# A change to a kernel

A Trainium2 kernel in raw Bass. Each change is traced through the code before it is run; then its result is given, and at the end why.

## The inputs

From the reference program:

~~~python
kernel_name = 'mk_adaln_d2_jaxref_r8_26f376'
~~~

The reference program's inputs, by name, type and shape:

~~~text
L0_attn_x: float32 [16, 256, 128]
L0_attn_Wq: float32 [128, 128]
L0_attn_Wk: float32 [128, 128]
L0_attn_Wv: float32 [128, 128]
L0_attn_Wo: float32 [128, 128]
L0_attn_gn_weight: float32 [128]
L0_attn_gn_bias: float32 [128]
L0_ffn_gate_w: float32 [128, 8]
L0_ffn_w1: float32 [8, 128, 512]
L0_ffn_w2: float32 [8, 512, 128]
L0_c: float32 [16, 128]
L0_wmod: float32 [128, 768]
L1_attn_W_in: float32 [552, 128]
L1_attn_W_dt: float32 [256, 8]
L1_attn_b_dt: float32 [256]
L1_attn_A_log: float32 [256, 16]
L1_attn_D: float32 [256]
L1_attn_conv_w: float32 [256, 1, 4]
L1_attn_conv_b: float32 [256]
L1_attn_W_out: float32 [128, 256]
L1_attn_ln_g: float32 [128]
L1_attn_ln_b: float32 [128]
L1_ffn_rms_weight: float32 [128]
L1_ffn_gate_w: float32 [8, 128]
L1_ffn_w1: float32 [8, 448, 128]
L1_ffn_w2: float32 [8, 128, 448]
L1_ffn_w3: float32 [8, 448, 128]
L1_c: float32 [16, 128]
L1_wmod: float32 [128, 768]
~~~

## The kernel

This version passes the check below. Parts that the changes do not touch are left out, as marked.

~~~python
from contextlib import ExitStack
import numpy as np
import concourse.bass as bass
from concourse import mybir
F32 = mybir.dt.float32
BF16 = mybir.dt.bfloat16
U32 = mybir.dt.uint32
ALU = mybir.AluOpType
ACT = mybir.ActivationFunctionType
AX = mybir.AxisListType.X
P = 128
B, L, D = 16, 256, 128
NCH = L // P
PAIRS = B // 2
# ... lines 15 to 18 left out
DI, NST, KCONV, RDT = 256, 16, 4, 8
NH = DI // P
# ... lines 21 to 27 left out
C_DEC, C_MASK, C_INVT, C_TRI, C_BLK, C_AVG, C_ID = 0, 1594, 128, 256, 384, 512, 1024
C_PAR, C_IOTA, C_IOTA8, C_REP = 1152, 1154, 1218, 1226
C_T72, C_I128, C_VAL, C_PAD, C_END = 1258, 1330, 1458, 1522, 2618
# ... lines 31 to 41 left out
    same = p[:, None] // DH == p[None, :] // DH
# ... lines 43 to 57 left out
def ticker(eng, sem, per_round=0):
    n = [0]
    def tick(ins):
        ins.then_inc(sem, 1)
        n[0] += 1
    def settle(rnd=0):
        eng.wait_ge(sem, rnd * per_round + n[0])
    def ends():
        assert n[0] == per_round, (sem, n[0], per_round)
    return tick, settle, ends
def pause(eng, passed):
    eng.sem_inc(passed, 1)
def semaphores(nc, ctx, prefix=""):
    taken = []
    def clear():
        nc.clear_and_free_semaphores(taken)
        nc.all_engine_barrier()
    def sem(n):
        taken.append(nc.alloc_semaphore(name=prefix + n))
        return taken[-1]
    ctx.callback(clear)
    return sem
# ... lines 80 to 84 left out
def setup_phase(nc, d, m, ps):
    with ExitStack() as ctx:
        sem = semaphores(nc, ctx)
        def sb(n, s, dt=F32):
            return ctx.enter_context(nc.sbuf_tensor(n, s, dt))
        cT = sb("cT", [P, 2, B])
        wmod = sb("wmod", [P, 2, 6 * D])
# ... lines 92 to 140 stand in the diff
            tick(dve.memset(m.eps[:, 3:4], -SMALL_E))
# ... lines 142 to 168 stand in the diff
        def sb(n, s, dt=F32):
            return ctx.enter_context(nc.sbuf_tensor(n, s, dt))
# ... lines 171 to 189 left out
        gate = sb("gate", [P, B, D])
# ... lines 191 to 202 left out
        S = {n: sem("a1_" + n) for n in names}
        ident = m.const[:, C_ID:C_ID + P]
        block = ctx.enter_context(nc.Block())
        bT, bP, bQ, bY, bM = ps[0], ps[1], ps[2], ps[3], ps[4]
# ... lines 207 to 209 left out
        def rounds(eng, body):
# ... lines 211 to 216 left out
            for i in range(PAIRS, PAIRS + STAGES - 1):
                body(*stage(i), i % 2)
        def later(n):
            return not (isinstance(n, int) and n == 0)
# ... lines 221 to 228 stand in the diff
            def layer_moments(n):
                dve.wait_ge(S["l_st"], Q * n + Q)
                if later(n):
# ... lines 232 to 248 left out
            def keys_on(n):
                dve.wait_ge(S["kt_ps"], n + 1)
                dve.tensor_tensor(kt0[:], bQ[:, 0:2 * D].rearrange("p (s d) -> p s d", s=2),
                                  m.const[:, C_INVT:C_INVT + D].unsqueeze(1).broadcast_to([P, 2, D]), ALU.mult)\
                    .then_inc(S["kt0"], 1)
            def state_blocks(n):
                dve.wait_ge(S["state_ps"], n + 1)
                dve.tensor_tensor(state[:], bQ[:, 0:2 * D].rearrange("p (s d) -> p s d", s=2),
# ... lines 257 to 262 stand in the diff
                    dve.tensor_tensor(prob[:, k, j].rearrange("p (c a) t -> p c (a t)", c=NCH),
                                      bS[i % 3][:, :].rearrange("p (c t) -> p c t", c=NCH),
                                      m.const[:, C_MASK + 2 * j * P:C_MASK + (2 * j + 2) * P].unsqueeze(1).broadcast_to(
                                          [P, NCH, 2 * P]), ALU.mult).then_inc(S["sc_sb"], 1)
            def group_statistics(n):
                dve.wait_ge(S["y_ps"], n + 1)
                pause(dve, S["v_passed"])
                for k in range(2):
                    dve.bn_stats(gst[:, k, :], bY[:, k * L:(k + 1) * L]).then_inc(S["g_st"], 1)
# ... lines 272 to 281 left out
            def group_variance(n):
                dve.wait_ge(S["g_own"], 3 * n + 1)
                dve.tensor_tensor(gm2[:], gm[:, :, 0], gm[:, :, 0], ALU.mult).then_inc(S["g_own"], 1)
                dve.wait_ge(S["g_own"], 3 * n + 2)
                dve.tensor_tensor(gvar[:], gm[:, :, 1], gm2[:], ALU.subtract).then_inc(S["g_own"], 1)
# ... lines 287 to 292 stand in the diff
                dve.tensor_scalar(gsc[:], gr[:], m.gn[:, 0:1], None, ALU.mult).then_inc(S["g_sc"], 1)
                dve.wait_ge(S["g_sc"], n + 1)
                dve.tensor_tensor(gbi[:], gm[:, :, 0], gsc[:], ALU.mult).then_inc(S["g_aff"], 1)
# ... lines 296 to 301 stand in the diff
                for k in range(2):
                    dve.tensor_tensor(att[:, 2 * k:2 * k + 2, :],
                                      bY[:, k * L:(k + 1) * L].rearrange("p (c d) -> p c d", c=2),
                                      gate[:, bass.ds(2 * n + k, 1), :].broadcast_to([P, NCH, D]), ALU.mult)\
                        .then_inc(S["att"], 1)
                dve.wait_ge(S["att"], 2 * n + 2)
                xs = m.x_res[:, bass.ds(n * Q, Q), :]
                dve.tensor_tensor(xs, att[:], xs, ALU.add).then_inc(S["x_new"], 1)
# ... lines 310 to 325 left out
            def softmax_shift(n):
                own, settle, _ = ticker(dve, S["rt_own"], 3)
# ... lines 328 to 343 left out
            def body(n0, n1, n2, n3, n4, odd):
# ... lines 345 to 384 left out
                if n3 is not None:
                    second_shift(n3)
            rounds(dve, body)
# ... lines 388 to 397 stand in the diff
                pool.tensor_scalar(m.dskip[:, h, :], ident, m.bcol[:, h, 2:3], 1.0, ALU.mult, ALU.mult)\
                    .then_inc(S["w_own"], 1)
            pool.tensor_copy(m.spread[:], m.const[:, C_REP + NST:C_REP + 2 * NST].unsqueeze(2).broadcast_to(
                [P, NST, P])).then_inc(S["w_own"], 1)
            pool.wait_ge(S["w_own"], NH + 2)
            pool.memset(m.spread[32:64], 0.0).then_inc(S["w_own"], 1)
            pool.wait_ge(S["w_own"], NH + 3)
            pool.wait_ge(S["w_prep"], 1)
            pool.tensor_scalar(m.aneg[:], m.aneg[:], -1.0, 1.0, ALU.mult, ALU.mult).then_inc(S["w_own"], 1)
            pool.wait_ge(S["w_own"], NH + 4)
# ... lines 408 to 411 left out
            pool.sem_inc(S["kept"], 1)
            rounds(pool, body)
            pool.wait_ge(S["kept"], PAIRS + 1)
# ... lines 415 to 422 stand in the diff
                for q in range(Q):
                    act.activation(xb[:, q, :], m.x_res[:, n * Q + q, :], ACT.Identity, bias=xshift[:, q:q + 1],
# ... lines 425 to 485 left out
            def body(n0, n1, n2, n3, n4, odd):
# ... lines 487 to 504 left out
                    normalise(n0)
                if n3 is not None:
# ... lines 507 to 512 stand in the diff
            flat = lambda t: t.rearrange("p s t -> p (s t)")
# ... lines 514 to 526 left out
            def scores(n, w, first, end):
# ... lines 528 to 530 left out
                for i in range(first, end):
# ... lines 532 to 534 left out
                    rows = slice(32 * j, 32 * j + 32)
# ... lines 536 to 552 left out
            def keys(n):
                pe.matmul(bP[:, :], m.wk, flat(hT[:]), start=True, stop=True).then_inc(S["k_ps"], 1)
# ... lines 555 to 565 left out
            def turn_again(n, n1):
# ... lines 567 to 569 left out
                for q in range(Q):
# ... lines 571 to 576 stand in the diff
                    mm = pe.matmul(bY[:, q * D:(q + 1) * D], yf[:, q * P:(q + 1) * P], m.wo, start=True, stop=True)
                mm.then_inc(S["out_ps"], 1)
            def logits(n, n3):
                pe.wait_ge(S["h2"], 2 * n + 2)
                if n3 is not None:
                    pe.wait_ge(S["g_own"], 3 * n3 + 1)
# ... lines 583 to 636 left out
def route_phase(nc, d, m, ps):
    with ExitStack() as ctx:
        sem = semaphores(nc, ctx)
        def sb(n, s, dt=F32):
            return ctx.enter_context(nc.sbuf_tensor(n, s, dt))
# ... lines 642 to 647 left out
        s_in, s_own, s_out, s_back = sem("rt_in"), sem("rt_own"), sem("rt_out"), sem("rt_back")
        ident = m.const[:, C_ID:C_ID + P]
# ... lines 650 to 660 left out
        def _(dve):
            tick, settle, _ = ticker(dve, s_own)
# ... lines 663 to 682 left out
def gather_phase(nc, d, m, ps):
    with ExitStack() as ctx:
        new = semaphores(nc, ctx, "")
        def sem(n):
            return [new(f"{n}{k}") for k in range(2)]
        def sb(n, s, dt=F32):
            return ctx.enter_context(nc.sbuf_tensor(n, s, dt))
# ... lines 690 to 730 left out
def expert_phase(nc, d, m, ps):
    N = B * CAP // 2
    with ExitStack() as ctx:
        sem = semaphores(nc, ctx)
        def sb(n, s, dt=F32):
            return ctx.enter_context(nc.sbuf_tensor(n, s, dt))
# ... lines 737 to 792 left out
def combine_phase(nc, d, m, ps):
    with ExitStack() as ctx:
        sem = semaphores(nc, ctx)
        def sb(n, s, dt=F32):
            return ctx.enter_context(nc.sbuf_tensor(n, s, dt))
# ... lines 798 to 802 left out
        gate = sb("gate2", [P, B, D])
        out = sb("moe0", [P, 2, NCH, D])
        names = "hot pick yst pickT_ps pickT y_ps ysl prod".split()
        S = {n: [sem(f"c_{n}{k}") for k in range(2)] for n in names}
        s_gate, s_out, s_sum = (sem("c_" + n) for n in ("gate", "out_ps", "sum"))
        ident = m.const[:, C_ID:C_ID + P]
# ... lines 809 to 907 left out
SCAN_J = NST // 2
# ... lines 909 to 914 stand in the diff
        def sb(n, s, dt=F32):
            return ctx.enter_context(nc.sbuf_tensor("s_" + n, s, dt))
        stats, mv = sb("stats", [P, TILES, 6]), sb("mv", [P, TILES, 2])
        lnv, rstd, shift = (sb(n, [P, TILES]) for n in ("lnv", "rstd", "shift"))
        ostats, omv = sb("ostats", [P, NCH, 6]), sb("omv", [P, NCH, 2])
        olnv, orstd, oshift = (sb(n, [P, NCH]) for n in ("olnv", "orstd", "oshift"))
# ... lines 921 to 925 left out
        low = sb("low", [P, L])
# ... lines 927 to 932 left out
        BT = sb("BT", [P, 2, NCH, NST])
        bc = sb("bc", [P, 2, L], BF16)
        r1 = sb("r1", [P, L])
        dA = sb("dA", [P, RING, NH, 2, L])
# ... lines 937 to 942 stand in the diff
        oh, og = sb("oh", [P, NCH, D]), sb("og", [P, NCH, D])
# ... lines 944 to 950 stand in the diff
        CONV_B = 0
# ... lines 952 to 960 left out
        def _(dve):
# ... lines 962 to 987 left out
            def finish(step, b, k):
                if step == 0:
                    dve.wait_ge(S["y_part"], 8 * b + 8)
                    dve.wait_ge(S["z_ready"], b + 1)
                    dve.tensor_tensor(yz[:], bY[:, :].rearrange("p (c d) -> p c d", c=NCH), z[:, k], ALU.mult)\
                        .then_inc(S["yz"], 1)
                if step == 2:
                    dve.wait_ge(S["out_ps"], b + 1)
                    pause(dve, S["v_passed"])
                    for c in range(NCH):
                        dve.bn_stats(ostats[:, c, :], bZ[:, c * D:(c + 1) * D]).then_inc(S["ostats"], 1)
                    dve.wait_ge(S["ostats"], 2 * b + 2)
                    pause(dve, S["v_passed"])
                    for c in range(NCH):
                        dve.bn_aggr(omv[:, c, :], ostats[:, c, :]).then_inc(S["ost"], 1)
                if step == 3:
                    dve.wait_ge(S["ors"], b + 1)
                    dve.wait_ge(S["ost"], 2 * b + 2)
                    dve.scalar_tensor_tensor(oshift[:], omv[:, :, 0], -1.0, orstd[:], ALU.mult, ALU.mult)\
                        .then_inc(S["oshift"], 1)
            def recur(b, j):
# ... lines 1009 to 1014 stand in the diff
                dve.wait_ge(S["scanned"], 8 * b + j + 1)
# ... lines 1016 to 1032 stand in the diff
                dve.wait_ge(S["done"], B + 1)
            lesser(0)
            sequences(dve, body, last)
        @block.scalar
        def _(act):
            act.preload_act_table_set(EXPLN)
            def rstds(i, first, end):
# ... lines 1040 to 1042 left out
                act.activation(rstd[:, first:end], lnv[:, first:end], ACT.Exp, scale=-0.5).then_inc(S["rs"], 1)
            def prepare(step, b, k):
# ... lines 1045 to 1051 left out
                if step == 0.5:
                    act.wait_ge(S["xT"], b + 1)
                    if not (isinstance(b, int) and b <= 1):
                        act.wait_ge(S["hres"], b - 1)
                    act.activation(hT[:, k, BACK:], bX[:, 0:L], ACT.Identity, bias=m.modT[:, 1, 0, bass.ds(b, 1)],
# ... lines 1057 to 1062 stand in the diff
                                   ACT.Copy).then_inc(S["BT"], 1)
                    act.activation(bc[:, k, :], bX[:, 0:L], ACT.Copy).then_inc(S["hi"], 1)
                if step == 2:
# ... lines 1066 to 1070 left out
                    act.activation(e[:], soft[:], ACT.Exp, scale=-1.0).then_inc(S["e_ready"], 1)
# ... lines 1072 to 1076 left out
                if step == 4:
                    act.wait_ge(S["xs_ps"], b + 1)
# ... lines 1079 to 1089 left out
            def finish(step, b, k):
                if step == 0:
                    act.wait_ge(S["yzT_ps"], b + 1)
                    act.activation(yzT[:], bZ[:, :].rearrange("p (h t) -> p h t", h=NH), ACT.Copy)\
                       .then_inc(S["yzT"], 1)
                if step == 2:
                    act.wait_ge(S["ost"], 2 * b + 2)
                    act.activation(olnv[:], omv[:, :, 1], ACT.Ln, bias=m.eps[:, 0:1]).then_inc(S["oln"], 1)
                    act.wait_ge(S["oln"], b + 1)
                    act.activation(orstd[:], olnv[:], ACT.Exp, scale=-0.5).then_inc(S["ors"], 1)
                if step == 3:
                    act.wait_ge(S["oshift"], b + 1)
                    act.wait_ge(S["og"], 2 * b + 2)
                    for c in range(NCH):
                        act.activation(oh[:, c, :], bZ[:, c * D:(c + 1) * D], ACT.Identity, bias=oshift[:, c:c + 1],
                                       scale=orstd[:, c:c + 1]).then_inc(S["o_read"], 1)
            def decays(b, k, j, free):
                if j == 0:
                    act.wait_ge(S["dt_ready"], b + 1)
                if free:
                    act.wait_ge(S["scanned"], 8 * b + j - RING + 1)
                for h in range(NH):
                    for n in range(2):
                        ins = act.activation(dA[:, j % RING, h, n, 1:], dt[:, k, h, 1:], ACT.Exp,
                                             scale=m.aneg[:, h, 2 * j + n:2 * j + n + 1])
# ... lines 1115 to 1132 stand in the diff
            rstds(0, 0, NCH)
            act.wait_ge(S["shift"], 1)
            for j in (0, 0.5, 1, 2, 3, 4, 5):
                prepare(j, 0, 0)
# ... lines 1137 to 1144 left out
        def _(sp):
# ... lines 1146 to 1158 stand in the diff
                pause(pool, S["p_passed"])
                pool.tensor_copy(bc[64:128, k, :], r1[64:128, :]).then_inc(S["mid"], 1)
                pool.wait_ge(S["mid"], b + 1)
                pool.tensor_tensor(bc[96:128, k, :], r1[96:128, :], bc[96:128, k, :], ALU.subtract)\
                    .then_inc(S["bc_parts"], 1)
                pool.wait_ge(S["bc_parts"], b + 1)
                pause(pool, S["p_passed"])
            def cubic(b):
# ... lines 1167 to 1170 left out
                pool.tensor_scalar(cub[:], sq[:], SQ_C, 1.0, ALU.add, ALU.mult).then_inc(S["cub"], 1)
# ... lines 1172 to 1180 left out
            def keep(b, k):
                pool.wait_ge(S["h"], b + 1)
                if not (isinstance(b, int) and b <= 1):
                    pool.wait_ge(S["out_ps"], b - 1)
                pause(pool, S["p_passed"])
                pool.tensor_copy(hres[:, k, :], hT[:, k, BACK:]).then_inc(S["hres"], 1)
# ... lines 1187 to 1190 left out
            def residual(b):
                pool.wait_ge(S["o_read"], 2 * b + 2)
                pool.wait_ge(S["done"], b + 1)
                pool.tensor_tensor(og[:], oh[:], gate[:, 0, bass.ds(b, 1), :].broadcast_to([P, NCH, D]), ALU.mult)\
                    .then_inc(S["og"], 1)
                pool.wait_ge(S["og"], 2 * b + 3)
                pool.tensor_tensor(og[:], og[:], gate[:, 1, bass.ds(b, 1), :].broadcast_to([P, NCH, D]), ALU.add)\
                    .then_inc(S["og"], 1)
                pool.wait_ge(S["og"], 2 * b + 4)
                pause(pool, S["p_passed"])
                xs = m.x_res[:, bass.ds(b * NCH, NCH), :]
                pool.tensor_tensor(xs, xs, og[:], ALU.add).then_inc(S["done"], 1)
            def inputs(b, k, j, free):
# ... lines 1204 to 1209 left out
                for c in range(NCH):
                    for n in range(2):
# ... lines 1212 to 1237 stand in the diff
            cubic(0)
            steps(0, 0)
# ... lines 1240 to 1244 left out
        def _(pe):
            def prepare(step, b, k):
# ... lines 1247 to 1261 left out
                if step == 2:
                    pe.wait_ge(S["low"], b + 1)
                    pe.wait_ge(S["hi"], b + 1)
                    pe.wait_ge(S["BT"], b + 1)
                    for h in range(NH):
# ... lines 1267 to 1280 stand in the diff
                    for c in range(NCH):
                        mm = pe.matmul(bZ[:, c * DI:(c + 1) * DI], hT[:, k, BACK + c * P:BACK + (c + 1) * P],
                                       m.w_in[:, DI:2 * DI], start=True, stop=True)
# ... lines 1284 to 1292 left out
            def finish(step, b, k, more):
                if step == 0:
                    pe.wait_ge(S["yz"], b + 1)
                    pe.wait_ge(S["z_ready"], b + 2 if more else b + 1)
                    for h in range(NH):
                        for c in range(NCH):
                            mm = pe.transpose(bZ[:, h * L + c * P:h * L + (c + 1) * P], yz[:, c, h * P:(h + 1) * P],
                                              ident)
                    mm.then_inc(S["yzT_ps"], 1)
                if step == 1:
                    pe.wait_ge(S["yzT"], b + 1)
                    pe.wait_ge(S["hres"], b + 1)
                    for c in range(NCH):
                        o = bZ[:, c * D:(c + 1) * D]
                        for h in range(NH):
                            pe.matmul(o, yzT[:, h, c * P:(c + 1) * P], m.w_outT[:, h, :], start=(h == 0), stop=False)
                        mm = pe.matmul(o, hres[:, k, c * P:(c + 1) * P], ident, start=False, stop=True)
                    mm.then_inc(S["out_ps"], 1)
            def C_rows(b, k, j, first):
                if j == 0:
                    pe.wait_ge(S["bc_parts"], b + 1)
# ... lines 1314 to 1320 stand in the diff
            def turn_inputs(b, k, j, first):
                pe.wait_ge(S["dbuT"], 8 * b + j + 1)
                if not (first and j < 2):
                    pe.wait_ge(S["scanned"], 8 * b + j - 1)
                out = bDbu[j % 2].rearrange("p (h n t) -> p h n t", h=NH, n=2)
                for h in range(NH):
                    for n in range(2):
                        for c in range(NCH):
                            mm = pe.transpose(out[:, h, n, c * P:(c + 1) * P],
                                              dbuT[:, j % RING, c, n, h * P:(h + 1) * P], ident)
# ... lines 1331 to 1355 stand in the diff
                        turn_inputs(b + 1, 1 - k, 0, False)
                    if j > 0:
# ... lines 1358 to 1373 stand in the diff
MOE_TILES = MAX_TILES + MAX_TILES % 2
ASSIGN = TILES * TOPK
def router_phase(nc, d, m, ps):
    with ExitStack() as ctx:
        sem = semaphores(nc, ctx, "r_")
        def sb(n, s, dt=F32):
            return ctx.enter_context(nc.sbuf_tensor("r_" + n, s, dt))
# ... lines 1381 to 1388 left out
        rows = sb("rows", [P, Q, D])
        gate = sb("gate", [P, B, D])
# ... lines 1391 to 1397 left out
        S = {n: sem(n) for n in names}
        ident = m.const[:, C_ID:C_ID + P]
# ... lines 1400 to 1540 left out
def slots_phase(nc, d, m, ps):
    with ExitStack() as ctx:
        sem = semaphores(nc, ctx, "m_")
        def sb(n, s, dt=F32):
            return ctx.enter_context(nc.sbuf_tensor("m_" + n, s, dt))
# ... lines 1546 to 1548 left out
        before = sb("before", [P, P])
# ... lines 1550 to 1566 left out
        own, s_cnt, s_ps, s_map = sem("own"), sem("cnt"), sem("ps"), sem("map")
# ... lines 1568 to 1590 left out
        def _(dve):
            tick, settle, _ = ticker(dve, own)
# ... lines 1593 to 1672 left out
def moe_phase(nc, d, m, ps):
    with ExitStack() as ctx:
        new = semaphores(nc, ctx, "x_")
        passed = new("passed")
        def sem(n):
            return [new(f"{n}{k}") for k in range(2)]
        def sb(n, s, dt=F32):
            return ctx.enter_context(nc.sbuf_tensor("x_" + n, s, dt))
# ... lines 1681 to 1685 left out
        src = (sb("src0", [P, 1], U32), sb("src1", [P, 1], U32))
        dst = (sb("dst0", [P, 1], U32), sb("dst1", [P, 1], U32))
        xg = (sb("xg0", [P, D]), sb("xg1", [P, D]))
        names = "src rows xT_ps xT ag_ps a h hT_ps hT y_ps y y_free dst sent".split()
        S = {n: sem(n) for n in names}
        FREE = "h hT y_ps hT_ps y y_free".split()
        ident = m.const[:, C_ID:C_ID + P]
# ... lines 1693 to 1802 left out
                    dve.tensor_copy(src[k][:], m.from_row[:, bass.ds(2 * r + 2 + k, 1)]).then_inc(S["src"][k], 1)
# ... lines 1804 to 1812 left out
                    dve.tensor_copy(dst[k][:], m.to_row[:, bass.ds(2 * r + k, 1)]).then_inc(S["dst"][k], 1)
# ... lines 1814 to 1816 left out
                dve.tensor_copy(src[k][:], m.from_row[:, k:k + 1]).then_inc(S["src"][k], 1)
            steps(dve, step)
def output_phase(nc, d, m, ps):
    with ExitStack() as ctx:
        new = semaphores(nc, ctx, "o_")
        def sem(n):
            return [new(f"{n}{k}") for k in range(2)]
        def sb(n, s, dt=F32):
            return ctx.enter_context(nc.sbuf_tensor("o_" + n, s, dt))
# ... lines 1826 to 1830 left out
        gate = sb("gate", [P, B, D])
        names = "loaded wy sum gated o stored o_free".split()
        S = {n: sem(n) for n in names}
# ... lines 1834 to 1887 left out
def build(nc, d, out, phases=99):
    with ExitStack() as ctx:
        def sb(n, s, dt=F32):
            return ctx.enter_context(nc.sbuf_tensor(n, s, dt))
        m = Mem()
        m.out = out
        m.const = sb("const", [P, C_END])
        m.x_res = sb("x_res", [P, TILES, D])
        m.silu_c = sb("silu_c", [P, 2, B])
        m.modT = sb("modT", [P, 2, 4, B])
        m.gates = sb("gates", [B, 2, 3 * D])
        m.eps = sb("eps", [P, 8])
        m.ones128 = sb("ones128", [P, P])
        m.wq, m.wk, m.wv, m.wo = (sb(n, [P, D])[:] for n in ("wq", "wk", "wv", "wo"))
        m.gate0 = sb("gate0", [P, E0])[:]
        m.gn = sb("gn", [P, 2])[:]
        m.w_in = sb("w_in", [P, 2 * DI + P])[:]
        m.bcol = sb("bcol", [P, NH, 3 + NST])[:]
# ... lines 1906 to 1908 left out
        m.aneg = sb("aneg", [P, NH, NST])
        m.gates_d = nc.dram_tensor("gates_d", (B, 6 * D), F32).ap()
        m.gate1 = sb("gate1", [P, E1 + 1])[:]
        m.w_outT = sb("w_outT", [P, NH, D])[:]
        m.wdt = sb("wdt", [P, DI])
        banks = ctx.enter_context(nc.psum_tensor("bank", [P, 8 * 512], F32))
        ps = [banks[:, 512 * i:512 * (i + 1)] for i in range(8)]
        m.steps = [banks[:, 1024 * i:1024 * (i + 1)] for i in range(2)]
        with ExitStack() as layer:
# ... lines 1918 to 1923 stand in the diff
            m.xn2 = sb("xn2", [P, TILES, D])
            m.xin = sb("xin", [P, E0, B * CAP])
            m.yT = sb("yT", [P, E0, B * CAP])
            for ph in LAYER0[:max(phases - 1, 0)]:
                ph(nc, d, m, ps)
        with ExitStack() as layer:
            def sb(n, s, dt=F32):
                return layer.enter_context(nc.sbuf_tensor(n, s, dt))
# ... lines 1932 to 1942 left out
        if phases < 11:
            s_out = ctx.enter_context(nc.semaphore("stored"))
# ... lines 1945 to 1986 left out
~~~

## The check

Each version is built for the chip and then run in the instruction-level simulator with its race detector on. The run must end, and the outputs must be finite and agree with the reference within bounds. A version can fail by a data race, a semaphore race, a deadlock, NaN or inf, wrong values, a read of memory that it has not written, or a refusal by the build. The simulator fills memory that was never written with NaN and refuses most reads of bytes that still belong to an earlier tile.

## Change 1, to the kernel above

~~~diff
--- before.py
+++ after.py
@@ -92,49 +92,62 @@
         lnrow = sb("lnrow", [B, 2, D])
         sgn = sb("sgn", [B, 2, 2 * D])
         mag = sb("mag", [B, 2, 2 * D])
-        s_c, s_w, s_x, s_sc, s_mod, s_row = (sem("ld_c"), sem("ld_mod"), sem("ld_x"), sem("silu_c"),
-                                             sem("mod_ps"), sem("v_own0"))
-        s_gates, s_kept = sem("gates"), sem("gates_kept")
+        s_c, s_w, s_x, s_wx, s_sc = (sem(n) for n in ("ld_c", "ld_mod", "ld_x", "ld_w", "silu_c"))
+        s_row, s_mod, s_own, s_gates = (sem(n) for n in ("row_ps", "mod_ps", "v_own0", "gates"))
         block = ctx.enter_context(nc.Block())
         BIG = [(m.x_res[:, 8 * i:8 * i + 8, :],
                 d["x"][4 * i:4 * i + 4].rearrange("b (c t) d -> t (b c) d", t=P)) for i in range(4)]
-        SMALL = [(m.wq, d["wqT"]), (m.wk, d["wkT"]), (m.wv, d["wvT"]), (m.wo, d["woT"]), (m.gate0, d["gate0"]),
-                 (m.gn, d["gn"]), (m.w_in, d["winT"]), (m.bcol, d["cols"]), (m.gate1, d["gate1T"]),
-                 (m.w_outT, d["woutT"]), (m.wdt[32:32 + RDT + 1, :], d["wdtT"]),
-                 (m.taps, d["taps"].partition_broadcast(P).rearrange("p k c -> p (k c)"))]
+        FIRST = [(m.wq, d["wqT"]), (m.wk, d["wkT"]), (m.wv, d["wvT"])]
+        LATER = [(m.wo, d["woT"]), (m.gate0, d["gate0"]), (m.gn, d["gn"])]
+        LAST = [(m.w_in, d["winT"]), (m.bcol, d["cols"]),
+                (m.taps, d["taps"].partition_broadcast(P).rearrange("p k c -> p (k c)")), (m.gate1, d["gate1T"]),
+                (m.w_outT, d["woutT"]), (m.wdt[32:32 + RDT + 1, :], d["wdtT"])]
         @block.sync
         def _(sp):
             sp.dma_start(cT[:], d["cT"]).then_inc(s_c, 16)
             sp.dma_start(lnrow[:], d["lnrow"]).then_inc(s_c, 16)
             sp.dma_start(wmod[:], d["wmod"]).then_inc(s_w, 16)
-            sp.dma_start(m.const[:], d["const"]).then_inc(s_w, 16)
-            for dst, src in BIG:
-                sp.dma_start(dst, src).then_inc(s_x, 16)
-            for dst, src in SMALL:
-                sp.dma_start(dst, src).then_inc(s_x, 16)
-            sp.wait_ge(s_gates, 1)
-            sp.dma_start(m.gates_d[:, :], m.gates[:].rearrange("b l g -> b (l g)")).then_inc(s_kept, 16)
-            sp.wait_ge(s_kept, 16)
-            sp.wait_ge(s_x, 16 * (len(BIG) + len(SMALL)))
+            sp.dma_start(*BIG[0]).then_inc(s_x, 16)
+            sp.dma_start(m.const[:, 0:C_T72], d["const"][:, 0:C_T72]).then_inc(s_x, 16)
+            sp.dma_start(*BIG[1]).then_inc(m.late["x1"], 16)
+            sp.dma_start(m.const[:, C_T72:], d["const"][:, C_T72:]).then_inc(m.late["masks"], 16)
+            for i in (2, 3):
+                sp.dma_start(*BIG[i]).then_inc(m.late["x2"], 16)
+            for dst, src in LAST:
+                sp.dma_start(dst, src).then_inc(m.late["layer1"], 16)
+            sp.wait_ge(s_x, 32)
         @block.scalar
         def _(act):
             act.wait_ge(s_c, 32)
             act.activation(m.silu_c[:], cT[:], ACT.Silu).then_inc(s_sc, 1)
+            for dst, src in FIRST:
+                act.dma_start(dst, src).then_inc(s_wx, 16)
+            for dst, src in LATER:
+                act.dma_start(dst, src).then_inc(m.late["output"], 16)
+            act.wait_ge(s_gates, 1)
+            act.dma_start(m.gates_d[:, :], m.gates[:].rearrange("b l g -> b (l g)")).then_inc(m.late["gates"], 16)
+            act.wait_ge(s_wx, 16 * len(FIRST))
         @block.tensor
         def _(pe):
             pe.wait_ge(s_sc, 1)
-            pe.wait_ge(s_w, 32)
-            for ly in range(2):
-                for k, w in enumerate((0, 1, 3, 4)):
-                    pe.matmul(ps[ly][:, k * B:(k + 1) * B], wmod[:, ly, w * D:(w + 1) * D], m.silu_c[:, ly, :],
-                              start=True, stop=True)
+            pe.wait_ge(s_w, 16)
+            def rows(ly):
                 for k, w in enumerate((2, 5)):
                     mm = pe.matmul(ps[2 + ly][0:B, k * D:(k + 1) * D], m.silu_c[:, ly, :],
                                    wmod[:, ly, w * D:(w + 1) * D], start=True, stop=True)
-            mm.then_inc(s_mod, 1)
+                mm.then_inc(s_row, 1)
+            def columns(ly):
+                for k, w in enumerate((0, 1, 3, 4)):
+                    mm = pe.matmul(ps[ly][:, k * B:(k + 1) * B], wmod[:, ly, w * D:(w + 1) * D], m.silu_c[:, ly, :],
+                                   start=True, stop=True)
+                mm.then_inc(s_mod, 1)
+            rows(0)
+            rows(1)
+            columns(0)
+            columns(1)
         @block.vector
         def _(dve):
-            tick, settle, _ = ticker(dve, s_row)
+            tick, settle, _ = ticker(dve, s_own)
             tick(dve.memset(m.eps[:, 0:1], LN_EPS))
             tick(dve.memset(m.eps[:, 1:2], RMS_EPS))
             tick(dve.memset(m.eps[:, 2:3], 1.0 + SMALL_E))
@@ -142,27 +155,30 @@
             tick(dve.memset(m.eps[:, 4:5], SQ_B))
             tick(dve.memset(m.gates[:, 0, 2 * D:3 * D], 0.0))
             tick(dve.memset(m.ones128[:], 1.0 / D))
-            dve.wait_ge(s_mod, 1)
+            dve.wait_ge(s_row, 2)
             for ly in range(2):
+                rows = ps[2 + ly][0:B, 0:2 * D]
+                tick(dve.tensor_scalar(sgn[:, ly, :], rows, 0.0, 2.0, ALU.is_ge, ALU.mult))
+            settle()
+            tick(dve.tensor_scalar(sgn[:], sgn[:], -1.0, None, ALU.add))
+            settle()
+            for ly in range(2):
+                tick(dve.tensor_tensor(mag[:, ly, :], sgn[:, ly, :], ps[2 + ly][0:B, 0:2 * D], ALU.mult))
+            settle()
+            for ly in range(2):
+                tick(dve.scalar_tensor_tensor(m.gates[:, ly, 0:2 * D], mag[:, ly, :], 0.25, sgn[:, ly, :],
+                                              ALU.max, ALU.mult))
+            settle()
+            dve.wait_ge(s_c, 32)
+            tick(dve.tensor_tensor(m.gates[:, 1, 2 * D:3 * D], m.gates[:, 1, 0:D], lnrow[:, 1, :], ALU.mult))
+            settle()
+            dve.tensor_tensor(m.gates[:, 1, 0:D], m.gates[:, 1, 0:D], lnrow[:, 0, :], ALU.mult).then_inc(s_gates, 1)
+            for ly in range(2):
+                dve.wait_ge(s_mod, ly + 1)
                 for k in range(4):
                     tick(dve.tensor_scalar(m.modT[:, ly, k, :], ps[ly][:, k * B:(k + 1) * B],
                                            float(k % 2), None, ALU.add))
-                rows = ps[2 + ly][0:B, 0:2 * D]
-                tick(dve.tensor_scalar(sgn[:, ly, :], rows, 0.0, 2.0, ALU.is_ge, ALU.mult))
-            settle()
-            tick(dve.tensor_scalar(sgn[:], sgn[:], -1.0, None, ALU.add))
-            settle()
-            for ly in range(2):
-                tick(dve.tensor_tensor(mag[:, ly, :], sgn[:, ly, :], ps[2 + ly][0:B, 0:2 * D], ALU.mult))
-            settle()
-            for ly in range(2):
-                tick(dve.scalar_tensor_tensor(m.gates[:, ly, 0:2 * D], mag[:, ly, :], 0.25, sgn[:, ly, :],
-                                              ALU.max, ALU.mult))
-            settle()
-            dve.wait_ge(s_c, 32)
-            tick(dve.tensor_tensor(m.gates[:, 1, 2 * D:3 * D], m.gates[:, 1, 0:D], lnrow[:, 1, :], ALU.mult))
-            settle()
-            dve.tensor_tensor(m.gates[:, 1, 0:D], m.gates[:, 1, 0:D], lnrow[:, 0, :], ALU.mult).then_inc(s_gates, 1)
+            settle()
 def attention_phase(nc, d, m, ps):
     with ExitStack() as ctx:
         sem = semaphores(nc, ctx)
@@ -221,8 +237,11 @@
         @block.vector
         def _(dve):
             dve.memset(vp[:], 0.0).then_inc(S["v_zero"], 1)
-            dve.wait_ge(S["gate"], 16)
             def layer_norm(n):
+                if isinstance(n, int) and n == 2:
+                    dve.wait_ge(m.late["x1"], 16)
+                if isinstance(n, int) and n == 3:
+                    dve.wait_ge(m.late["x2"], 32)
                 pause(dve, S["v_passed"])
                 for q in range(Q):
                     dve.bn_stats(stats[:, q, :], m.x_res[:, n * Q + q, :]).then_inc(S["l_st"], 1)
@@ -257,6 +276,8 @@
                                   m.const[:, C_BLK:C_BLK + D].unsqueeze(1).broadcast_to([P, 2, D]), ALU.mult)\
                     .then_inc(S["state"], 1)
             def masks(n, first, end):
+                if not later(n) and first == 0:
+                    dve.wait_ge(m.late["masks"], 16)
                 for i in range(first, end):
                     k, j = divmod(i, 4)
                     dve.wait_ge(S["sc_ps"], 8 * n + i + 1)
@@ -287,6 +308,8 @@
                 dve.wait_ge(S["g_own"], 3 * n + 3)
                 dve.tensor_scalar(gvar[:], gvar[:], 0.0, None, ALU.max).then_inc(S["g_var"], 1)
             def group_affine(n):
+                if not later(n):
+                    dve.wait_ge(m.late["output"], 48)
                 dve.wait_ge(S["g_rs"], n + 1)
                 if later(n):
                     dve.wait_ge(S["yn"], 2 * n)
@@ -296,6 +319,8 @@
                 dve.wait_ge(S["g_aff"], 2 * n + 1)
                 dve.tensor_scalar(gbi[:], gbi[:], -1.0, m.gn[:, 1:2], ALU.mult, ALU.add).then_inc(S["g_aff"], 1)
             def residual(n):
+                if not later(n):
+                    dve.wait_ge(S["gate"], 16)
                 dve.wait_ge(S["out_ps"], n + 1)
                 if later(n):
                     dve.wait_ge(S["x_new"], n)
@@ -388,10 +413,12 @@
             dve.wait_ge(S["probs"], PAIRS)
         @block.sync
         def _(sp):
+            sp.wait_ge(m.late["gates"], 16)
             sp.dma_start(gate[:], gate_rows(m, GA0)).then_inc(S["gate"], 16)
             sp.wait_ge(S["gate"], 16)
         @block.gpsimd
         def _(pool):
+            pool.wait_ge(m.late["layer1"], 96)
             pool.tensor_tensor(m.wc[:], m.w_in[:, 0:DI].unsqueeze(1).broadcast_to([P, KCONV, DI]),
                                m.taps.rearrange("p (k c) -> p k c", k=KCONV), ALU.mult).then_inc(S["w_own"], 1)
             for h in range(NH):
@@ -415,8 +442,10 @@
         @block.scalar
         def _(act):
             act.preload_act_table_set(EXPLN)
-            act.activation(m.aneg[:], m.bcol[:, :, 3:], ACT.Exp).then_inc(S["w_prep"], 1)
             act.wait_ge(S["v_zero"], 1)
+            def growth():
+                act.wait_ge(m.late["layer1"], 96)
+                act.activation(m.aneg[:], m.bcol[:, :, 3:], ACT.Exp).then_inc(S["w_prep"], 1)
             def second_norm(n):
                 act.wait_ge(S["x_shift"], n + 1)
                 act.wait_ge(S["kept"], n + 1)
@@ -507,6 +536,8 @@
                     second_rstd(n3)
                 if n1 is not None:
                     values(n1, 1 - odd)
+                if isinstance(n3, int) and n3 == 0:
+                    growth()
             rounds(act, body)
         @block.tensor
         def _(pe):
@@ -571,6 +602,8 @@
                     mm = pe.transpose(bT[:, q * P:(q + 1) * P], xb[:, q, :], ident)
                 mm.then_inc(S["xb_T"], 1)
             def output(n):
+                if not later(n):
+                    pe.wait_ge(m.late["output"], 48)
                 pe.wait_ge(S["yn"], 2 * n + 2)
                 yf = flat(ynT[:])
                 for q in range(Q):
@@ -909,6 +942,7 @@
 BACK = KCONV - 1
 RING = 4
 AHEAD = 3
+SHARED = (0, 1, 3)
 def scan_phase(nc, d, m, ps):
     with ExitStack() as ctx:
         sem = semaphores(nc, ctx, "s_")
@@ -937,6 +971,8 @@
         dbuT = sb("dbuT", [P, RING, NCH, 2, DI])
         hs = sb("hs", [P, 2, NH, 2, L])
         hc = sb("hc", [P, 2, NH, 2, L])
+        Crow = sb("Crow", [P, 2, len(SHARED), L])
+        C_d = nc.dram_tensor("C_rows", (2, len(SHARED), L), F32).ap()
         yz = sb("yz", [P, NCH, DI])
         yzT = sb("yzT", [P, NH, L])
         gate = sb("gate", [P, 2, B, D])
@@ -944,7 +980,8 @@
         names = ("v_passed p_passed v_pre init dbuT B_ps C_ps dA_ready scanned hc_ready y_part "
                  "cub small least e_ready sq over st rs shift xn xT h hres xs_ps bc_ps z_ps low BT "
                  "u_ready z_ready dt_ps pos abs ln soft dt_ready dtu_ready dtuT_ps dtuT hi r1 mid bc_parts oln gate "
-                 "yz yzT_ps yzT out_ps ostats ost ors oshift o_read og done").split()
+                 "yz yzT_ps yzT out_ps ostats ost ors oshift o_read og done "
+                 "C_kept C_spread shared y_shared").split()
         S = {n: sem(n) for n in names}
         ident = m.const[:, C_ID:C_ID + P]
         bDbu, bC, bY, bX, bZ = m.steps, ps[4], ps[5], ps[6], ps[7]
@@ -1009,6 +1046,8 @@
                 flat = lambda a: a.rearrange("p h n t -> p (h n t)")
                 dve.wait_ge(S["B_ps"], 8 * b + j + 1)
                 dve.wait_ge(S["dA_ready"], 8 * b + j + 1)
+                if j - 2 in SHARED:
+                    dve.wait_ge(S["shared"], len(SHARED) * b + SHARED.index(j - 2) + 2)
                 dve.tensor_tensor_scan(flat(hs[:, j % 2]), flat(dA[:, j % RING]), bDbu[j % 2], 0.0,
                                        ALU.mult, ALU.add).then_inc(S["scanned"], 1)
             def times_C(b, j, first):
@@ -1016,17 +1055,22 @@
                 dve.wait_ge(S["C_ps"], 8 * b + j + 1)
                 if not (first and j < 2):
                     dve.wait_ge(S["y_part"], 8 * b + j - 1)
-                dve.tensor_tensor(hc[:, j % 2], hs[:, j % 2],
-                                  bC[:, :].rearrange("p (n t) -> p n t", n=2).unsqueeze(1).broadcast_to(
-                                      [P, NH, 2, L]), ALU.mult).then_inc(S["hc_ready"], 1)
+                if j - 2 in SHARED:
+                    dve.wait_ge(S["y_shared"], len(SHARED) * b + SHARED.index(j - 2) + 1)
+                own = 1 if j in SHARED else 2
+                dve.tensor_tensor(hc[:, j % 2, :, 0:own], hs[:, j % 2, :, 0:own],
+                                  bC[:, 0:own * L].rearrange("p (n t) -> p n t", n=own).unsqueeze(1).broadcast_to(
+                                      [P, NH, own, L]), ALU.mult).then_inc(S["hc_ready"], 1)
             def body(b, k, first, prepares):
                 for j in range(SCAN_J):
                     recur(b, j)
-                    if not first:
+                    if not first and j != 3:
                         finish(j, b - 1, 1 - k)
                     if prepares and j == 4:
                         lesser(b + 1)
                     times_C(b, j, first)
+                    if not first and j == 3:
+                        finish(j, b - 1, 1 - k)
             def last(b, k):
                 for j in range(SCAN_J):
                     finish(j, b, k)
@@ -1057,6 +1101,8 @@
                                    scale=m.modT[:, 1, 1, bass.ds(b, 1)]).then_inc(S["h"], 1)
                 if step == 1:
                     act.wait_ge(S["bc_ps"], b + 1)
+                    if not (isinstance(b, int) and b == 0):
+                        act.wait_ge(S["C_kept"], 16 * len(SHARED) * b)
                     act.activation(low[:], bX[:, 0:L], ACT.Identity, bias=ident[:, 32 + RDT:33 + RDT])\
                        .then_inc(S["low"], 1)
                     act.activation(BT[:, k], bX[:, L:L + NCH * NST].rearrange("p (c n) -> p c n", c=NCH),
@@ -1115,18 +1161,20 @@
                 ins.then_inc(S["dA_ready"], 1)
             def body(b, k, first, prepares):
                 for j in range(SCAN_J):
+                    if prepares and j in (4, 5):
+                        prepare(j, b + 1, 1 - k)
                     if j + AHEAD < SCAN_J:
                         decays(b, k, j + AHEAD, not (first and j + AHEAD < RING))
                     elif prepares:
                         decays(b + 1, 1 - k, j + AHEAD - SCAN_J, True)
-                    if prepares and j != 2:
-                        prepare(j, b + 1, 1 - k)
+                    if prepares and j == 0:
+                        prepare(0, b + 1, 1 - k)
+                        prepare(0.5, b + 1, 1 - k)
+                    if prepares and j == 1:
+                        prepare(1, b + 1, 1 - k)
+                        prepare(2, b + 1, 1 - k)
                     if not first:
                         finish(j, b - 1, 1 - k)
-                    if prepares and j == 0:
-                        prepare(0.5, b + 1, 1 - k)
-                    if prepares and j == 2:
-                        prepare(j, b + 1, 1 - k)
             def last(b, k):
                 for j in range(SCAN_J):
                     finish(j, b, k)
@@ -1146,13 +1194,31 @@
             for i, first in enumerate((GA1, GL1)):
                 sp.dma_start(gate[:, i], gate_rows(m, first)).then_inc(S["gate"], 16)
             sp.wait_ge(S["gate"], 32)
+            def spread_C(b, k):
+                sp.wait_ge(S["low"], b + 1)
+                if not (isinstance(b, int) and b == 0):
+                    sp.wait_ge(S["C_spread"], 16 * len(SHARED) * b)
+                for i, j in enumerate(SHARED):
+                    row = NST + 2 * j + 1
+                    sp.dma_start(C_d[k, i:i + 1, :], low[row:row + 1, :]).then_inc(S["C_kept"], 16)
+                sp.wait_ge(S["C_kept"], 16 * len(SHARED) * (b + 1))
+                if not (isinstance(b, int) and b <= 1):
+                    sp.wait_ge(S["shared"], len(SHARED) * (b - 1) + 1)
+                for i in range(len(SHARED)):
+                    sp.dma_start(Crow[:, k, i, :], C_d[k, i, :].partition_broadcast(P)).then_inc(S["C_spread"], 16)
+            spread_C(0, 0)
+            spread_C(1, 1)
+            with sp.Fori(0, PAIRS - 1, 1) as r:
+                spread_C(2 * r + 2, 0)
+                spread_C(2 * r + 3, 1)
+            sp.wait_ge(S["C_spread"], 16 * len(SHARED) * B)
         @block.gpsimd
         def _(pool):
             def split(b, k):
                 pool.wait_ge(S["low"], b + 1)
                 pool.wait_ge(S["hi"], b + 1)
                 if not (isinstance(b, int) and b == 0):
-                    pool.wait_ge(S["dbuT"], 8 * b - 2)
+                    pool.wait_ge(S["dbuT"], 8 * b + 3)
                 pause(pool, S["p_passed"])
                 pool.tensor_tensor(r1[64:128, :], low[64:128, :], bc[64:128, k, :], ALU.subtract).then_inc(S["r1"], 1)
                 pool.wait_ge(S["r1"], b + 1)
@@ -1212,26 +1278,40 @@
                         ins = pool.tensor_scalar(dbuT[:, j % RING, c, n, :], dtuT[:, k, c, :],
                                                  BT[:, k, c, 2 * j + n:2 * j + n + 1], 1.0, ALU.mult, ALU.mult)
                 ins.then_inc(S["dbuT"], 1)
+            def shared_C(b, k, j, first):
+                i = SHARED.index(j)
+                pool.wait_ge(S["C_spread"], 16 * len(SHARED) * (b + 1))
+                pool.wait_ge(S["scanned"], 8 * b + j + 1)
+                if j >= 2 or not first:
+                    pool.wait_ge(S["y_part"], 8 * b + j - 1)
+                if j - 2 in SHARED:
+                    pool.wait_ge(S["y_shared"], len(SHARED) * b + SHARED.index(j - 2) + 1)
+                pool.tensor_tensor(hc[:, j % 2, :, 1], hs[:, j % 2, :, 1],
+                                   Crow[:, k, i, :].unsqueeze(1).broadcast_to([P, NH, L]), ALU.mult)\
+                    .then_inc(S["shared"], 1)
             def body(b, k, first, prepares):
                 for j in range(SCAN_J):
+                    if j - 1 in SHARED:
+                        shared_C(b, k, j - 1, first)
                     if prepares and j == 5:
                         times_u(b + 1, 1 - k)
-                    if not first and j == 5:
-                        residual(b - 1)
                     if j + AHEAD < SCAN_J:
                         inputs(b, k, j + AHEAD, not (first and j + AHEAD < RING))
                     elif prepares:
                         inputs(b + 1, 1 - k, j + AHEAD - SCAN_J, True)
-                    if prepares and j == 2:
-                        split(b + 1, 1 - k)
-                        keep(b + 1, 1 - k)
                     if prepares and j == 3:
                         cubic(b + 1)
                     if prepares and j == 4:
                         steps(b + 1, 1 - k)
+                    if not first and j == 6:
+                        residual(b - 1)
+                    if prepares and j == 7:
+                        split(b + 1, 1 - k)
+                        keep(b + 1, 1 - k)
             for _ in range(2):
                 pool.sem_inc(S["og"], 1)
             pool.sem_inc(S["done"], 1)
+            pool.sem_inc(S["shared"], 1)
             pool.wait_ge(S["gate"], 32)
             split(0, 0)
             keep(0, 0)
@@ -1267,14 +1347,15 @@
                         mm = pe.matmul(bX[:, h * L:(h + 1) * L], m.wdt[32:33 + RDT, h * P:(h + 1) * P],
                                        low[32:33 + RDT, :], start=True, stop=True)
                     mm.then_inc(S["dt_ps"], 1)
-                if step == 3:
+                if step in (3, 3.5):
                     pe.wait_ge(S["abs"], b + 1)
                     pe.wait_ge(S["pos"], b + 1)
-                    for h in range(NH):
+                    for h in range(NH)[:1] if step == 3 else range(NH)[1:]:
                         for tap in range(KCONV):
                             mm = pe.matmul(bX[:, h * L:(h + 1) * L], m.wc[:, tap, h * P:(h + 1) * P],
                                            hT[:, k, tap:tap + L], start=(tap == 0), stop=(tap == KCONV - 1))
-                    mm.then_inc(S["xs_ps"], 1)
+                    if step == 3.5:
+                        mm.then_inc(S["xs_ps"], 1)
                 if step == 4:
                     if not (isinstance(b, int) and b <= 1):
                         pe.wait_ge(S["o_read"], 2 * b - 2)
@@ -1314,7 +1395,7 @@
                     pe.wait_ge(S["mid"], b + 1)
                 if not (first and j == 0):
                     pe.wait_ge(S["hc_ready"], 8 * b + j)
-                for n in range(2):
+                for n in range(1 if j in SHARED else 2):
                     mm = pe.matmul(bC[:, n * L:(n + 1) * L], m.spread[:, 2 * j + n, :], bc[:, k, :],
                                    start=True, stop=True)
                 mm.then_inc(S["C_ps"], 1)
@@ -1331,25 +1412,34 @@
                 mm.then_inc(S["B_ps"], 1)
             def sum_states(b, k, j, first):
                 part = lambda c, h: bY[:, c * DI + h * P:c * DI + (h + 1) * P]
-                if j == 0:
+                if j == 0 and not first:
+                    pe.wait_ge(S["yz"], b)
+                if j == 1:
                     pe.wait_ge(S["u_ready"], 2 * b + 2)
-                    if not first:
-                        pe.wait_ge(S["yz"], b)
                     for c in range(NCH):
                         for h in range(NH):
                             pe.matmul(part(c, h), u[:, k, h, c * P:(c + 1) * P], m.dskip[:, h, :],
-                                      start=(c == 0 and h == 0), stop=False, skip_group_check=True)
+                                      start=False, stop=False, skip_group_check=True)
                 pe.wait_ge(S["hc_ready"], 8 * b + j + 1)
-                for n in range(2):
+                for n in range(1 if j in SHARED else 2):
                     for c in range(NCH):
                         for h in range(NH):
                             mm = pe.matmul(part(c, h), hc[:, j % 2, h, n, c * P:(c + 1) * P], ident,
-                                           is_transpose=True, start=False,
+                                           is_transpose=True, start=(j == 0 and n == 0 and c == 0 and h == 0),
                                            stop=(j == SCAN_J - 1 and n == 1), skip_group_check=True)
                 mm.then_inc(S["y_part"], 1)
+            def sum_shared(b, j):
+                pe.wait_ge(S["shared"], len(SHARED) * b + SHARED.index(j) + 2)
+                for c in range(NCH):
+                    for h in range(NH):
+                        mm = pe.matmul(bY[:, c * DI + h * P:c * DI + (h + 1) * P], hc[:, j % 2, h, 1, c * P:(c + 1) * P],
+                                       ident, is_transpose=True, start=False, stop=False, skip_group_check=True)
+                mm.then_inc(S["y_shared"], 1)
             def body(b, k, first, prepares):
                 for j in range(SCAN_J):
                     C_rows(b, k, j, first)
+                    if j - 2 in SHARED:
+                        sum_shared(b, j - 2)
                     if j + 1 < SCAN_J:
                         turn_inputs(b, k, j + 1, first)
                     elif prepares:
@@ -1358,16 +1448,19 @@
                         sum_states(b, k, j - 1, first)
                     elif not first:
                         sum_states(b - 1, 1 - k, SCAN_J - 1, False)
-                    if prepares:
-                        prepare(j, b + 1, 1 - k)
+                    if prepares and j == 0:
+                        prepare(0, b + 1, 1 - k)
                     if not first:
                         finish(j, b - 1, 1 - k, prepares)
+                    if prepares:
+                        for step in {0: (1,), 1: (2,), 3: (3,), 4: (3.5, 4), 5: (5,)}.get(j, ()):
+                            prepare(step, b + 1, 1 - k)
             def last(b, k):
                 sum_states(b, k, SCAN_J - 1, False)
                 for j in range(SCAN_J):
                     finish(j, b, k, False)
-            for j in range(SCAN_J):
-                prepare(j, 0, 0)
+            for step in (0, 1, 2, 3, 3.5, 4, 5):
+                prepare(step, 0, 0)
             turn_inputs(0, 0, 0, True)
             sequences(pe, body, last)
 MAX_TILES = (B * L * TOPK + E1 * (P - 1)) // P
@@ -1918,6 +2011,8 @@
             def sb(n, s, dt=F32):
                 return layer.enter_context(nc.sbuf_tensor(n, s, dt))
             m.taps = sb("taps", [P, KCONV * DI])[:]
+            late = semaphores(nc, layer, "late_")
+            m.late = {n: late(n) for n in ("gates", "x1", "x2", "masks", "output", "layer1")}
             setup_phase(nc, d, m, ps)
             m.probs = sb("probs", [P, NCH, B * E0])
             m.places = sb("places", [P, NCH, B * E0])
~~~

### Trace

1. Hunks in order.
- Setup loads: one SP list becomes `s_x` (BIG[0], const below C_T72), `s_wx` (wq, wk, wv on the scalar queue) and six `m.late` semaphores. PE writes rows to ps[2], ps[3], then columns to ps[0], ps[1]. `s_row` and `s_mod` now count per layer.
- Setup DVE: gates first, then modT.
- Attention: waits on x1, x2, masks, output, gate, gates and layer1. `growth()` moves to the round with n3 == 0.
- Scan: SHARED = (0, 1, 3), `Crow`, DRAM `C_d`, and semaphores C_kept, C_spread, shared, y_shared.
- DVE `recur`, `times_C` and finish order; ACT, Pool and PE step order; SP `spread_C`; `C_rows` and `sum_states` halves; new `sum_shared`; conv split into 3 and 3.5.
- Build: `late` semaphores in the layer stack.

2. Setup counts. `s_x` gets two DMAs and the wait is 32. `s_wx` gets three, waited at 48. `s_w` gets one, waited at 16. LAST has 6 entries against 96, LATER 3 against 48, x2 two against 32. Every wait needs the full sum, so no partial completion of a DMA can satisfy one. `wmod` and `lnrow`, which are freed after setup, have their loads awaited. The late transfers touch only m.* and gates_d.

3. Setup PSUM. DVE waits `s_row` 2, then reads ps[2] and ps[3] while PE writes ps[0] and ps[1], which are other banks. For ps[0] it waits `s_mod` 1 while PE may be in ps[1]. These are separate banks, so there is no collision. The gates store waits `s_gates`. That increment sits on the final write, and `settle()` precedes it, covering both layers and the zero memset.

4. Late x_res. BIG[0] holds tiles 0 to 7. With Q = 4 that is n = 0, 1. n = 2 waits x1 (tiles 8 to 15), n = 3 waits x2 before n = 4. Are 2 and 3 Python ints there? The head of `rounds` is left out. n4 is None until i = 4, and the epilogue shows STAGES - 1 static rounds, so i = 0..3 should be static. ACT reads x_res in normalise only after DVE's moments, so the order carries over.

5. Late constants. C_T72 = 1258 upward arrives under masks. Pool's C_REP slice ends at 1226 + 32 = 1258, just below the split. C_MASK + 8P = 2618 = C_END, and `masks` waits before its first read. `gn` is read in `group_affine` after output 48. `gate0` is read by PE after `output(0)`'s wait, with logits depending on x_new. Other readers in omitted lines cannot be checked.

6. Could `growth()` deadlock with Pool? Pool waits `w_prep` 1 before `sem_inc(S["kept"])`, and ACT runs growth at the end of the n3 == 0 round. ACT's `second_norm(0)` waits kept, but also x_shift. x_shift needs `second_rstd(0)`, which stands before growth in that round. So second_norm(0) lies in a later round and growth is reached first. Pool's body is omitted, but the kept gate belongs to a later stage.

7. SP `spread_C`. For b it waits low b+1 and C_spread 48b, stores three rows, waits C_kept 48(b+1), then broadcasts. `C_d[k]` is rewritten only after C_spread 48b, so the reads of b-2 are finished. DRAM read after write is closed by the C_kept wait. For b = 2 the Crow wait is shared 3+1 = 4: one seed plus three for b = 0. For b = 15 it is 43 = 1 + 3·14, the sum through b = 13. Fori gives r = 0..6, b = 2..15. The next round's increments start only after this round's total, so no semaphore race.

8. Row choice: `row = NST + 2 * j + 1`; spread uses C_REP + NST + (2j+1), the same state. Pool multiplies by the fp32 row, PE by the three bf16 parts, so the values agree.

9. `low` lifetime. ACT overwrites low for b+1 after C_kept 48(b+1). Pool's split now runs at j = 7: split(b+1) reads low late. Is ACT's next write, low(b+2), ordered after it? ACT waits bc_ps(b+2). PE issues that in body b+1 after `C_rows(b+1, 0)`, which waits bc_parts for b+1, and Pool sets bc_parts after its last r1 operation. Hence it is ordered; for the first trip, `C_rows(0,0)` waits bc_parts 1 likewise.

10. hs and hc. shared after j's product is 3b + i + 2. `recur(b,2)` waits 3b+2, recur 3 waits 3b+3, recur 5 waits 3b+4, matching j = 0, 1, 3. Pool's hc write waits y_part 8b+j-1. For b = 1, j = 0 that is 7, sum_states(0,6), the last reader of slot 0. For j = 3 it also waits y_shared 3b+2. DVE's j = 2, 3, 5 wait y_shared 3b+1, 3b+2, 3b+3. DVE and Pool touch n = 0 and n = 1, disjoint bytes. All four accesses are ordered.

11. PSUM accumulation in bY. The first write for b is the j = 0 fp32 transpose with start at c = h = 0. Page "PSUM — Partial Sum Buffer" of the Trainium skill says the clear covers the whole bank, later writes overwrite clear elements and set them, and fp32 transposes set bits. The other three parts overwrite. dskip matmuls then come at j = 1 with start=False over set bits and add. All of n = 0 covers 512 columns before that. Stop falls at j = 7, n = 1, and 7 is not in SHARED. The yz wait of b before j = 0 protects DVE's read. The yz product waits y_part 8b+8, and sum_shared precedes it on PE, where matmuls complete in order.

12. C_rows writes only n = 0 for shared j, and times_C reads `bC[:, 0:own * L]`, so nothing unwritten is read.

13. Pool cycle check. split(b+1) waits dbuT 8(b+1)+3: inputs(b+1, 0..2) run at j = 5, 6, 7, and the third precedes split, giving exactly that count. shared_C(b,0) at Pool j = 1 needs scanned 8b+1 and y_part 8b-1, both from earlier work. shared_C(b,1) at j = 2 needs y_part 8b, PE j = 0. shared_C(b,3) at j = 4 needs y_shared from PE j = 3.

14. ACT and PE cycle check. PE j = 0: prepare 0, finish 0, prepare 1, which needs ACT's 0.5 at j = 0, before ACT finish 0. ACT j = 1 prepare 2 needs PE j = 1, whose finish 1 needs yzT from ACT j = 0. ACT j = 4 prepare 4 stands before decays(b,7). PE j = 4 needs times_C(b,3) only, and decays through 6 are issued. ACT j = 5 prepare 5 needs PE j = 5 and Pool's times_u at j = 5, which need ACT's prepare 4. PE step 4 needs o_read 2b, ACT j = 3. ACT finish 3 needs DVE's oshift after times_C(b,3), which needs PE j = 3 only. No cycle.

15. ACT no longer calls prepare(3) in the loop, though the initial list has 3. Lines 1072 to 1076 are left out, so a step-3 branch cannot be excluded. Softplus's logarithm may be in step 2. This remains open.

16. Operands and space. Pool's multiply has SBUF inputs only; the scan's DVE product takes one PSUM input. Crow adds 6144 bytes; the visible scan tensors are well short of the limit. `late` clears at layer exit after every user.

17. Weighing: no printed line leads to a fault. The riskiest new access is Pool's write to `hc[:, j % 2, :, 1]`, closed by `pool.wait_ge(S["y_part"], 8 * b + j - 1)` and the y_shared waits of Pool and DVE. The remaining doubt is the dropped ACT step 3 and unseen readers of late constants. The forecast is a pass.

Verdict before the run: it passes the check (chance of passing: 82 in 100).

### Result

The version passed the check.

## Why change 1 passed

A near version failed with a data race:

~~~text
RaceCondition: Serialization hazard (Pool instruction with Q7 core 4 reading SBUF partitions 64-79 then Pool instruction with Q7 core 0 reading SBUF partitions 64-79): the earlier instruction is Pool instruction #110 and engine Pool is only synchronized with Pool instructions through #98 when the current instruction issues; two Q7 cores both reading, or both writing, the same 16 SBUF partitions at the same time can corrupt data and hang the Pool engine (seen on trn2 hardware). Make the Pool engine wait for the earlier instruction's completion before it issues the current one.
Earlier instruction:
[cut]
~~~

From that version to this one:

~~~diff
--- before.py
+++ after.py
@@ -1219,5 +1219,5 @@
                 pool.wait_ge(S["hi"], b + 1)
                 if not (isinstance(b, int) and b == 0):
-                    pool.wait_ge(S["dbuT"], 8 * b - 2)
+                    pool.wait_ge(S["dbuT"], 8 * b + 3)
                 pause(pool, S["p_passed"])
                 pool.tensor_tensor(r1[64:128, :], low[64:128, :], bc[64:128, k, :], ALU.subtract).then_inc(S["r1"], 1)
~~~

The easiest break was on the Pool queue. `split(b + 1, 1 - k)` moved from j = 2 to j = 7, so three `inputs` calls for the next sequence now stand before it.

By the printed pattern each call is four Pool instructions (two c, two n) and raises `dbuT` once. Body b reaches 8b+8 at j = 4 and 8b+11 at j = 7. The kept line, called with b+1, waits `8 * (b+1) + 3` = 8b+11, so all three calls have completed before the subtract on `[64:128]`.

The near version still waited 8(b+1) − 2 = 8b+6, the right count for j = 2. The full-height `inputs` instructions read partitions 64-79 through core 4, while the subtract starting at 64 reads them through core 0. That is the pair of cores in the message. Instruction #110 against synchronization through #98 leaves twelve instructions, which fits three calls of four; the pair is likely the third `inputs` call and the r1 subtract.

The deciding rule comes from the message: two Q7 cores must not read, or both write, the same 16 partitions at once. The GPSIMD skill page adds that consecutive Pool instructions are no barrier between cores. The added `hc` and `Crow` accesses have their own waits.

On a chip. No chip run of this version is shown, and a pass in the simulator leaves that open.

The trace in hindsight. The forecast was right. Step 13 computed the deciding count ("giving exactly that count") but only as a cycle check; no step asked about Q7 cores sharing partitions, the risk the near version exposes.

Step 14 is false twice. "PE j = 4 needs times_C(b,3) only": `turn_inputs` also waits `dbuT` 8b+6 and `scanned` 8b+4, and `prepare` waits `abs`, `pos` and `o_read`. "needs PE j=3 only": the scan before `times_C(b,3)` also needs `dA_ready` 8b+4, and ACT's finish 3 waits `og` too.

Steps 4, 6 and 16 leaned on left-out lines (round heads, stage placement, the space total). The pass settles, for the simulator, the open ACT step 3 and the unseen readers of late constants.

To carry over. When a Pool instruction on a partition slice that starts above partition 0 moves past full-height Pool instructions, recount its completion wait so that it covers the last of them, since the cores are counted from each operand's start partition.
